# A change to a kernel

A Trainium2 kernel in Tile. Each change is traced through the code before it is run; then its result is given, and at the end why.

## The inputs

From the reference program:

~~~python
kernel_name = 'mk_xattn_ffn_d1_seqx_r4_3b9cda'
~~~

The reference program's inputs, by name, type and shape:

~~~text
x: float32 [8, 256, 512]
ctx_2048: float32 [8, 256, 512]
mask_Bx1x2048_fk1: float32 [8, 1, 512]
L0_xattn_Wq: float32 [256, 256]
L0_xattn_bq: float32 [256]
L0_xattn_Wk: float32 [256, 256]
L0_xattn_bk: float32 [256]
L0_xattn_Wv: float32 [256, 256]
L0_xattn_bv: float32 [256]
L0_ffn_router_w: float32 [8, 512]
L0_ffn_shared_gate: float32 [352, 512]
L0_ffn_shared_up: float32 [352, 512]
L0_ffn_shared_down: float32 [512, 352]
L0_ffn_w_gate: float32 [8, 352, 512]
L0_ffn_w_up: float32 [8, 352, 512]
L0_ffn_w_down: float32 [8, 512, 352]
~~~

## The kernel

This version passes the check below. Parts that the changes do not touch are left out, as marked.

~~~python
from collections import deque
from contextlib import ExitStack
import concourse.bass as bass
import concourse.tile as tile
from concourse import mybir
from concourse.masks import make_identity, make_upper_triangular
from concourse._compat import with_exitstack
F32 = mybir.dt.float32
BF16 = mybir.dt.bfloat16
I32 = mybir.dt.int32
AF = mybir.ActivationFunctionType
ALU = mybir.AluOpType
AX = mybir.AxisListType
PSUM = bass.MemoryType.PSUM
P = 128
B, C, T = 8, 256, 512
HEADS, HD = 16, 16
E, I = 8, 352
NKC = T // P
ICH = [(0, 128), (128, 128), (256, 96)]
ECH = [(0, 128), (128, 128), (I - 128, 128)]
BIG = 1.0e6
EPS = 1e-5
# ... lines 24 to 33 stand in the diff
    tc: tile.TileContext,
    x: bass.AP,
    src: bass.AP,
    mask: bass.AP,
    Wq: bass.AP,
    bq: bass.AP,
    Wk: bass.AP,
# ... lines 41 to 51 left out
):
    nc = tc.nc
    ctx.enter_context(tc.manual_schedule())
    def pool(name, bufs, **kw):
        return ctx.enter_context(tc.tile_pool(name=name, bufs=bufs, **kw))
    const = pool("const", 1)
    wts = pool("wts", 1)
    one = pool("one", 1)
    two = pool("two", 2)
    three = pool("three", 3)
# ... lines 62 to 64 left out
    dram = pool("dram", 1, space=bass.MemoryType.DRAM)
# ... lines 66 to 68 left out
    ring = deque([1, 2, 0])
    def bank(shape, dt, name, own=False):
        ring.rotate(-1)
        i = 0 if own else ring[-1]
        if i == 0:
            return ps_m.tile(shape, dt, tag="long", name=name, bufs=1)
        if i in (3, 4):
            return ps_s.tile(shape, dt, tag=f"s{i - 2}", name=name)
        if i == 5:
            return ps_av.tile(shape, dt, tag="av", name=name)
        return ps_m.tile(shape, dt, tag="mm", name=name)
    turn = [0]
    def evacuate(dst, ps):
        turn[0] ^= 1
        if turn[0]:
            nc.vector.tensor_copy(dst, ps)
        else:
            nc.scalar.copy(dst, ps)
    BESIDE = [False]
    def multiply(ps, weights, moving, **flags):
        m = weights.shape[-1]
        step = 32 if BESIDE[0] else P
# ... lines 91 to 93 left out
    S = {}
    def load_batch(b):
        mb = one.tile([P, T], F32, tag="mb", name=f"mb{b}")
# ... lines 97 to 103 left out
        S[b] = {"x": xt}
    def load_square(W, queue=nc.scalar):
        nat = five.tile([P, 2, C], F32, tag="acc", name="wnat")
        queue.dma_start(out=nat, in_=W.rearrange("(o p) c -> p o c", p=P))
        return nat
    S[0] = {
        "x": three.tile([P, 2, T], F32, tag="x", name="x0"),
        "mb": one.tile([P, T], F32, tag="mb", name="mb0"),
        "ctx": one.tile([P, 2, T], F32, tag="ctx", name="ctx0"),
    }
# ... lines 114 to 139 left out
    rank = const.tile([P, E], F32, name="rank")
    identb = const.tile([P, P], BF16, name="identb")
    before = const.tile([P, P], BF16, name="before")
    onesb = const.tile([P, P], BF16, name="onesb")
    base0 = const.tile([P, E], F32, name="base0")
    upto = const.tile([P, E, E], F32, name="upto")
# ... lines 146 to 152 stand in the diff
    for i in range(2):
        HZ.append(const.tile([P, I], BF16, name=f"hz{i}"))
    bvb = const.tile([P, C], F32, name="bvb")
    NM = []
# ... lines 157 to 173 stand in the diff
        before.append(i)
    terms = const.tile([P, 2, 2, NG // 2], F32, name="terms")
# ... lines 176 to 205 left out
        for kc in range(2):
# ... lines 207 to 216 left out
        for kc in range(NKC):
# ... lines 218 to 222 left out
            nat = five.tile([P, T], F32, tag="acc", name="wnat")
            nc.sync.dma_start(out=nat[:n, :], in_=W[i0 : i0 + n, :])
            def go():
                pt = ps_m.tile([P, NKC, P], F32, tag="mm", name="pt")
                for kc in range(NKC):
                    nc.tensor.transpose(pt[:, kc, :n], nat[:n, kc * P : (kc + 1) * P], ident[:n, :n])
                nc.scalar.copy(dst[:, :, i0 : i0 + n], pt[:, :, :n])
            return go
        def down_rows(W, dst, hc):
            nat = five.tile([P, I], F32, tag="acc", name="wnat")
            nc.sync.dma_start(out=nat, in_=W[hc * P : (hc + 1) * P, :])
            def go():
                pt = ps_m.tile([P, 3, P], F32, tag="mm", name="pt")
                for ic, (i0, n) in enumerate(ICH):
                    nc.tensor.transpose(pt[:n, ic, :], nat[:, i0 : i0 + n], ident)
                cols = slice(hc * P, (hc + 1) * P)
                nc.scalar.copy(dst[:, 0:2, cols], pt[:, 0:2, :])
                nc.scalar.copy(dst[: ICH[2][1], 2, cols], pt[: ICH[2][1], 2, :])
# ... lines 241 to 247 left out
        todo = list(of(shared_gate, shared_up, shared_down, sguT, sdT))
        ahead = deque()
# ... lines 250 to 286 left out
            s["xm"] = one.tile([P, 2, T], F32, tag="xm", name=f"xm{b}")
        xm = s["xm"]
        mv, rs = s["stats", i]
        nc.gpsimd.tensor_scalar(xm[:, i, :], s["x"][:, i, :], mv[:, 0:1], rs, ALU.subtract, ALU.mult)
        nc.gpsimd.tensor_mul(xm[:, i, :], xm[:, i, :], s["mb"])
# ... lines 292 to 299 left out
        ps = ps_m.tile([P, C], F32, tag="mm", name="psv")
# ... lines 301 to 311 left out
        product, rows = project_v(b, sc)
        for kc in range(2):
            product(kc)
        rows()
    QK = {}
    EXTRA = {}
    def extra_rows(G, side, engine, which=(0, 1)):
# ... lines 319 to 326 left out
                    engine.tensor_scalar(t, S[b]["mb"], at, be, ALU.mult, ALU.add)
# ... lines 328 to 331 left out
        ps = ps_m.tile([P, T], F32, tag="mm", name="psk" if side else "psq")
# ... lines 333 to 345 left out
    def row_max(G, tci, half, tag="s1", later=False):
        q, k = QK[G]
        ps = ps_s.tile([P, 2, T], F32, tag=tag, name=tag)
# ... lines 349 to 362 left out
        q, _ = QK[0]
        ps = ps_m.tile([P, T], F32, tag="mm", name="psn")
# ... lines 365 to 368 left out
        q, _ = QK[G]
        turned = two.tile([P, 32], F32, tag="nmt", name="nmt")
        nc.vector.transpose(turned, NM[G % 2])
        def go():
            r = HD * (1 - G % 2) + 2
            for i in range(4):
                (nc.scalar if G == last - 1 and i % 2 else nc.sync).dma_start(
                    out=q[r : r + 97 : 32, :].rearrange("j (c i t) -> i j c t", i=4, t=32)[i],
                    in_=turned[32 * i : 32 * i + 16, :],
                )
# ... lines 379 to 381 left out
    def exp_scores(G, sc, half, tag="s2"):
        q, k = QK[G]
        if (G, sc) not in ET:
            ET[G, sc] = {}
        ps = ps_s.tile([P, 2, T], F32, tag=tag, name="s2")
# ... lines 387 to 424 left out
    def divide(G):
        b, g = divmod(G, NG)
        c, a = divmod(g, 2)
        u = UT.pop(G)
        if a == 0:
            OT[b, c] = one.tile([P, BLOCKS, 2, HD], F32, tag="O", name=f"O{G}")
        rd = two.tile([P, BLOCKS, 1], F32, tag="rd16", name="rd")
        nc.vector.reciprocal(rd[:, :, 0], u[:, :, 1 - a, 0])
        nc.vector.tensor_mul(rd[:, :, 0], rd[:, :, 0], mturn[:, b * BLOCKS : (b + 1) * BLOCKS])
        nc.vector.tensor_mul(OT[b, c][:, :, a, :], u[:, :, a, :], rd.to_broadcast([P, BLOCKS, HD]))
    def residual(b, tt, engine=nc.gpsimd):
        s = S[b]
        acc = five.tile([P, T], F32, tag="acc", name=f"acc{b}_{tt}")
        nc.vector.transpose(acc, OT.pop((b, tt)).rearrange("p n o d -> p (n o d)"))
        engine.tensor_add(acc, acc, s["x"][:, tt, :])
        s["acc", tt] = acc
    def token_stats(b, tt):
        S[b]["tstats", tt] = norm_stats(S[b]["acc", tt])
    def token_norm(b, tt, engine=nc.gpsimd):
        s = S[b]
        acc = s["acc", tt]
        mv, rs = s.pop(("tstats", tt))
        xn = one.tile([P, T], F32, tag="rd", name="xn")
        engine.tensor_scalar(xn, acc, mv[:, 0:1], rs, ALU.subtract, ALU.mult)
        engine.tensor_add(acc, acc, xn)
        s["xn", tt] = xn
    LATE = {}
    def late(tag, n=4):
        if tag not in LATE:
            LATE[tag] = one.tile([P, n, T], BF16, tag=tag, name="late_" + tag)
        return LATE[tag]
    def turn_tokens(b, tt):
        s = S[b]
        xn = s.pop(("xn", tt))
        if tt == 0:
            s["xT"] = two.tile([P, NKC, C], F32, tag="xT", name=f"xT{b}")
        ps = ps_m.tile([P, NKC, P], F32, tag="mm", name="pst")
        for kc in range(NKC):
# ... lines 463 to 480 stand in the diff
        both = one.tile([P, 2, n, E], F32, tag=f"r{n}_hit", name="hit")
        t = {}
        def sm(nm, k=E, dt=F32):
            t[nm] = one.tile([P, n, k], dt, tag=f"r{n}_" + nm, name=nm)
            return t[nm]
        def logits():
            ps = ps_m.tile([P, n, E], F32, tag="mm", name="psr")
            for i, tt in enumerate(tts):
                cols = slice(tt * P, (tt + 1) * P)
# ... lines 490 to 500 left out
        def shift():
# ... lines 502 to 512 left out
        def hit(i):
            t[i] = both[:, i]
            nc.vector.tensor_tensor(t[i], t["w" if i == 0 else "left"], wide(t["best"]), ALU.is_equal)
        def ranked(i):
            nc.vector.tensor_mul(t[i], t[i], rank2)
        def first(i):
            nc.vector.reduce_max(sm("first", 1)[:, :, 0], t[i], axis=AX.X)
        def only(i):
# ... lines 521 to 532 stand in the diff
            nc.vector.tensor_copy(sm("comb16", dt=BF16), t["w"])
        def parts():
            t["part"] = part = one.tile([P, 2, n, E], F32, tag=f"r{n}_part", name="part")
            nc.vector.scalar_tensor_tensor(part, both, 0.5, of_choice(t["comb16"]), ALU.mult, ALU.mult)
        def shares():
            t["who"] = who = two.tile([P, 2, n, 2], F32, tag=f"r{n}_who", name="who")
# ... lines 539 to 550 stand in the diff
        def count():
            h16 = t["h16"]
            t["ps"] = ps = ps_m.tile([P, n + 1, E], F32, tag="mm", name="psc")
# ... lines 554 to 565 left out
        def rows():
            t["part"] = part = one.tile([P, 2, n, E], F32, tag=f"r{n}_part", name="part")
            nc.vector.tensor_mul(part, both, of_choice(t["row"]))
# ... lines 569 to 571 left out
        def put_rows(i, c):
            t["at", i, c] = at = two.tile([P, 1], I32, tag=f"r{i}{c}_at", name="at")
# ... lines 574 to 582 left out
        of = lambda f, i: lambda: f(i)
        pick = lambda i: [of(best, i), of(hit, i), of(ranked, i)]
        chain = [
            logits, largest, shift, total, share_of, weights, *pick(0),
            of(first, 0), of(only, 0), left, *pick(1), of(first, 1), of(only, 1),
        ]
# ... lines 589 to 687 stand in the diff
        def numbers(what, n, engine, top):
            why = "experts and rows are bounded where they are counted"
            _, v = nc.values_load_multi_w_load_instructions(
                what[0:1, 0:n], engines=(engine,), min_val=0, max_val=top,
# ... lines 692 to 720 stand in the diff
                        start=(kc == 0), stop=(kc == NKC - 1),
                    )
            th = two.tile([P, I], F32, tag="th", name="eth")
            nc.scalar.activation(th, pg, AF.Tanh, scale=0.5)
# ... lines 725 to 756 stand in the diff
                if t < end:
                    todo.append((1.3, lambda t=t: gate_up_of(t)))
                if first + 2 <= t:
                    todo.append((0.7, lambda t=t: down_of(t - 2)))
# ... lines 761 to 772 stand in the diff
            [four.tile([P, T], F32, tag=tag, name="again") for tag in "qk" for _ in range(3)]
        )
        for _ in range(3):
            e = three.tile([P, 2, T], F32, tag="e", name="again2")
            room.extend(e[:, i, :] for i in range(2))
        byrow = zs.rearrange("(r c) t -> r c t", c=2)
        Z = []
        def rooms(pool, tag, n, tiles=1):
            for _ in range(tiles):
                z = pool.tile([P, n, 2, T], BF16, tag=tag, name="z_" + tag)
                Z.extend(z[:, j] for j in range(n))
        def all_rooms():
# ... lines 785 to 793 stand in the diff
        def results(n):
# ... lines 795 to 811 stand in the diff
        n = ICH[2][1]
        more = E if b < B - 1 else 0
        def product(ps, m, ic, more=0):
            i0, n = ICH[ic]
            return [
                lambda kc=kc: multiply(
                    ps, sguT[:, m, kc, i0 : i0 + n + more], s["xT"][:, kc, :], start=(kc == 0), stop=(kc == NKC - 1)
# ... lines 819 to 825 left out
        def first(ic=slice(0, 2)):
            nc.vector.scalar_tensor_tensor(t["h"][:, ic, :], t["th"][:, ic, :], 1.0, t[1][:, ic, :], ALU.add, ALU.mult)
# ... lines 828 to 833 left out
        def last():
# ... lines 835 to 840 left out
        def part(m, ic):
# ... lines 842 to 844 left out
        def fine(begin, end=None):
            todo = []
            def go(kc):
                if kc == 0:
                    todo.extend(begin())
                todo[kc]()
                if kc == NKC - 1 and end:
                    end()
            return [(0.43, lambda kc=kc: go(kc)) for kc in range(NKC)]
# ... lines 854 to 871 stand in the diff
                if halfway:
                    cols = slice((ic - 1) * T // 2, ic * T // 2)
                else:
                    cols = slice(0, T)
                nc.vector.scalar_tensor_tensor(acc[:, cols], t["y"][:, cols], 0.5, acc[:, cols], ALU.mult, ALU.add)
                if ic == 2 and b < NB - 1:
# ... lines 878 to 896 stand in the diff
            + fine(lambda: part(1, 0)) + fine(lambda: part(1, 1), (lambda: first(1)) if own else first)
            + (
                [(0.43, lambda tt=tt, ic=ic, half=half: down(tt, ic, half))
                 for tt in range(2) for half in range(2) for ic in range(3)]
                if own else
# ... lines 902 to 908 stand in the diff
    SHARED = [
        (10, 1), (11, 3), *((n, 1) for n in range(12, 25)), (25, 2), (26, 1), *((n, 1) for n in range(29, 32)),
        *((STEPS + n, 1) for n in range(5)), (STEPS + 5, 2), (STEPS + 6, 1), (STEPS + 7, 3), (STEPS + 8, 1),
# ... lines 912 to 917 stand in the diff
        *((STEPS + n, 1) for n in range(12, 16)),
    ]
    def spread(plan, items, at):
        items = [go[1] if isinstance(go, tuple) else go for go in items]
        for n, count in at:
            while len(plan) <= n:
                plan.append([])
            for _ in range(count):
                plan[n].append(items.pop(0))
        assert not items
    def busy(n, into=None):
        for _ in range(n):
# ... lines 930 to 938 left out
    s0["xm"] = one.tile([P, 2, T], F32, tag="xm", name="xm0")
# ... lines 940 to 944 left out
    def scaled(i):
        nc.scalar.mul(s0["xm"][:, i, :], s0["xm"][:, i, :], s0["stats", i][1])
# ... lines 947 to 949 left out
    ps = ps_m.tile([P, T], F32, tag="mm", name="psm")
    nc.tensor.matmul(ps, top, mrow, start=True, stop=True)
# ... lines 952 to 965 left out
    nc.vector.tensor_scalar(s0["xm"][:, 1, :], s0["xm"][:, 1, :], s0["stats", 1][1], None, ALU.mult)
# ... lines 967 to 973 left out
    for kc in range(2):
# ... lines 975 to 987 left out
    nc.gpsimd.tensor_copy(identb, ident)
    make_upper_triangular(nc, before, 1.0, diag=False)
    nc.gpsimd.memset(onesb, 1.0)
    nc.gpsimd.memset(upto, 0.0)
    for e in range(E):
        nc.gpsimd.memset(base0[:, e : e + 1], float(ROWS * e))
        nc.gpsimd.memset(upto[:, e, : e + 1], 1.0)
# ... lines 995 to 1003 stand in the diff
    mcol = const.tile([P, B * 4], F32, name="mcol")
    mturn = const.tile([P, B * BLOCKS], F32, name="mturn")
    mwide = two.tile([P, 4, 32], F32, tag="th", name="mwide")
    nc.sync.dma_start(
        out=mwide, in_=mask.rearrange("b o (n t) -> (b o n) t", t=32).rearrange("p (o t) -> p o t", o=1).to_broadcast([P, 4, 32])
# ... lines 1009 to 1011 left out
    for r in range(8):
# ... lines 1013 to 1027 left out
        elif r == 5:
# ... lines 1029 to 1032 left out
    best()
    casts, turns = expert_weights()
# ... lines 1035 to 1041 stand in the diff
        r0, r1 = (NS * part // PIECES, NS * (part + 1) // PIECES + (i == E * PIECES - 1))
        nc.sync.dma_start(
            out=xs[e * ROWS + r0 * P : e * ROWS + r1 * P, :].rearrange("(n p) t -> p n t", p=P),
            in_=blank.rearrange("p (o t) -> p o t", o=1).to_broadcast([P, r1 - r0, T]),
        )
        if i == 0:
            nc.sync.dma_start(out=whose.rearrange("(p n) w -> p n w", p=P), in_=nobody)
    clears = [(1.0, lambda i=i: clear(i)) for i in range(E * PIECES)]
    FFN = {
# ... lines 1051 to 1057 stand in the diff
        21: [(0, 0), (0, 1), (0, 2)], 23: [(1, 0), (1, 1)], 24: [(1, 2)],
        27: [(2, 0), (2, 1), (2, 2), (3, 0)], 28: [(3, 1), (3, 2)],
# ... lines 1060 to 1063 left out
    def project_pair(G):
        at = 8 * (G - 2)
# ... lines 1066 to 1068 left out
        def part(n, side, kc):
            def go():
                if kc == 0:
                    sides[side] = project_qk(G, side)
                sides[side][0](kc)
            put(n, go)
        def rows(n, side, a):
# ... lines 1076 to 1096 left out
    for G in range(2, last, 2):
        project_pair(G)
    for b in range(B):
        plan = later + [[] for _ in range(STEPS - len(later))]
# ... lines 1101 to 1112 left out
        if 0 < b < B - 1:
            spread(plan, route(b - 1), ROUTE)
            units, early = shared_units(b - 1, True)
            spread(plan, units, SHARED)
            plan[28].append(early)
        elif b == B - 1:
            units, early = shared_units(b - 1, True)
            spread(plan, units[:24], SOONER)
# ... lines 1121 to 1135 stand in the diff
            G = NG * b + g
            for h in range(8):
                st, half = divmod(h, 2)
                short = G == 0 and h < 6
                R = 8 * (G + 1) + h + LEAD - short
                if (G or h) and R // 8 < last:
                    row_max(R // 8, (R % 8) // 2, R % 2)
                largest = take_max(G + 1) if h == 7 - LEAD and G + 1 < last and not short else None
                final = R // 8 >= last
# ... lines 1145 to 1157 left out
                    attend(G - 1, NSTEP - 1)
                if largest:
# ... lines 1160 to 1174 stand in the diff
                            LATER[8 * G + n] = (lambda do=do, pb=pb, tt=pg // 2: do(pb, tt)), do
                    if LATER.get(8 * G + h, (0, turn_tokens))[1] is not turn_tokens:
                        LATER.pop(8 * G + h)[0]()
                n = 8 * g + h
                if b + 2 < B:
# ... lines 1180 to 1217 left out
    tiles, units = deque(tiles), deque(units)
    def some(todo, n):
        for _ in range(min(n, len(todo))):
# ... lines 1221 to 1273 stand in the diff
    "L0_ffn_router_w", "L0_ffn_shared_gate", "L0_ffn_shared_up", "L0_ffn_shared_down",
    "L0_ffn_w_gate", "L0_ffn_w_up", "L0_ffn_w_down",
]
_OUTS = [((B, C, T), "float32")]
def kernel(**inputs):
# ... lines 1279 to 1285 left out
    for name in _INS:
        a = _np.ascontiguousarray(inputs[name])
        arrays[f"in_{name}_dram"] = a
        args.append(nc.dram_tensor(f"in_{name}_dram", a.shape, _mybir.dt.from_np(a.dtype), kind="ExternalInput").ap())
    for i, (shape, dtype) in enumerate(_OUTS):
        dt = _mybir.dt.from_np(_np.dtype(dtype))
        args.append(nc.dram_tensor(f"out_{i}_dram", shape, dt, kind="ExternalOutput").ap())
# ... lines 1293 to 1297 left out
~~~

## The check

Each version is built for the chip and then run in the instruction-level simulator with its race detector on. The run must end, and the outputs must be finite and agree with the reference within bounds. A version can fail by a data race, a semaphore race, a deadlock, NaN or inf, wrong values, a read of memory that it has not written, or a refusal by the build. The simulator fills memory that was never written with NaN and refuses most reads of bytes that still belong to an earlier tile. Tile gives a tile its slot at its first write; tiles of one tag take their slots in the order in which the code first writes them, while other ready work may be reordered; a deadlock over slots is found when the kernel is built.

## Change 1, to the kernel above

~~~diff
--- before.py
+++ after.py
@@ -24,10 +24,14 @@
 NG = 4
 NSTEP = 4
 NB = B - 1
-NS = 2 * B - 1
+NS = 2 * B
 ROWS = NS * P
-NOWHERE = 1 << 20
+NOWHERE = 2 * ROWS
 NT = 2 * NS + E - 1
+SURE = 2 * 2 * NB - (E - 1)
+SIZES = (SURE, NT - SURE)
+STARTS = (0, SURE)
+SCALE = 2 * P
 @with_exitstack
 def xattn_ffn_kernel(
     ctx: ExitStack,
@@ -146,7 +150,7 @@
     eights = const.tile([P, 8], F32, name="eights")
     thirds = const.tile([P, 3], F32, name="thirds")
     ncol = const.tile([P, 1], F32, name="ncol")
-    tv = const.tile([P, NT], F32, name="tv")
+    tv = const.tile([P, max(SIZES)], F32, name="tv")
     place0 = const.tile([P, 2, 2], F32, name="place0")
     twice = const.tile([P, P], BF16, name="twice")
     HZ = []
@@ -157,17 +161,21 @@
     for i in range(2):
         nm = const.tile([P, 32], F32, name=f"nm{i}")
         NM.append(nm)
-    xs = dram.tile([P * P, T], BF16, name="xs")
+    xs = dram.tile([SCALE * P, T], BF16, name="xs")
     whose = dram.tile([E * ROWS + P, 2], F32, name="whose")
     gu16 = dram.tile([E, 2, I, T], BF16, name="gu16")
     d16 = dram.tile([E, T, I], BF16, name="d16")
     zs = dram.tile([2 * ROWS, T], BF16, name="zs")
     ACC = [[dram.tile([P, T], F32, name=f"accd{b}_{tt}") for tt in range(2)] for b in range(NB - 1)]
-    scattered = {}
+    scattered, FETCHED, LATE_ROWS = {}, [], []
     def scatter(to, rows, what, **bounds):
         i = nc.gpsimd.indirect_dma_start(
             to[:, :], bass.IndirectOffsetOnAxis(ap=rows, axis=0), what, None, **bounds
         ).ins
+        for j in FETCHED if to is xs else ():
+            tc.declare_no_dep(i, j, reason="these tiles hold rows of other batches alone")
+        if to is xs and FETCHED:
+            LATE_ROWS.append(i)
         before = scattered.setdefault(to.name, [])
         for j in before:
             tc.declare_no_dep(i, j, reason="no row is written twice")
@@ -463,18 +471,14 @@
             nc.tensor.transpose(ps[:, kc, :], xn[:, kc * P : (kc + 1) * P], ident)
         cols = slice(tt * P, (tt + 1) * P)
         nc.scalar.copy(s["xT"][:, :, cols], ps)
-        if (b, tt) == (B - 1, 1):
-            s["xTb"] = late("xm")[:, 0, :].rearrange("p (k n) -> p k n", n=P)
-            nc.vector.tensor_copy(s["xTb"], ps)
-        else:
-            s["xn", tt] = xn
-            if b == B - 1:
-                round_tokens(b, tt, nc.vector)
+        s["xn", tt] = xn
+        if b == B - 1:
+            round_tokens(b, tt, nc.vector)
     def round_tokens(b, tt, engine=nc.gpsimd):
         s = S[b]
         s["xnb", tt] = three.tile([P, T], BF16, tag="xnb", name="xnb")
         engine.tensor_copy(s["xnb", tt], s.pop(("xn", tt)))
-    def route(b, tts=(0, 1), sort=True, rows_first=False):
+    def route(b, tts=(0, 1), rows_first=False):
         n = len(tts)
         wide = lambda t: t.to_broadcast([P, n, E])
         rank2 = rank.rearrange("p (o e) -> p o e", o=1).to_broadcast([P, n, E])
@@ -521,12 +525,6 @@
             nc.vector.tensor_tensor(t[i], t[i], wide(t["first"]), ALU.is_equal)
         def left():
             nc.vector.scalar_tensor_tensor(sm("left"), t[0], -2.0, t["w"], ALU.mult, ALU.add)
-        def combine():
-            nc.vector.tensor_add(t[0], t[0], t[1])
-            comb16 = sm("comb16", dt=BF16)
-            nc.vector.tensor_mul(comb16, t["w"], t[0])
-            S[b]["comb"] = sm("comb")
-            nc.vector.tensor_copy(t["comb"], comb16)
         def of_choice(x):
             return x.rearrange("p (o t) e -> p o t e", o=1).to_broadcast([P, 2, n, E])
         def rounded():
@@ -539,12 +537,12 @@
             nc.vector.reduce_sum(who[:, :, :, 1], t["part"], axis=AX.X)
         def names():
             nc.vector.tensor_scalar(
-                t["who"][:, :, :, 0], place0[:, :, tts[0] : tts[0] + n], float(2 * b * C), None, ALU.add
+                t["who"][:, :, :, 0], place0[:, :, tts[0] : tts[0] + n], float(2 * b * C - NOWHERE), None, ALU.add
             )
         def name(i, c):
             k = tts[0] + i
             nc.gpsimd.tensor_scalar(
-                t["who"][:, c, i, :1], place0[:, c, k : k + 1], float(2 * b * C), None, ALU.add
+                t["who"][:, c, i, :1], place0[:, c, k : k + 1], float(2 * b * C - NOWHERE), None, ALU.add
             )
         def chosen():
             nc.vector.tensor_add(sm("h16", dt=BF16), t[0], t[1])
@@ -589,99 +587,129 @@
         places = [count, counted, rows, place]
         names_of = [rounded, parts, shares]
         each = lambda f: [lambda i=i, c=c: f(i, c) for i in range(n) for c in range(2)]
-        if not sort:
-            return chain + [combine]
         if rows_first:
             return chain + [chosen] + places + each(put_rows), names_of + each(put_names)
         return chain[:6] + [rounded] + chain[6:] + names_of[1:] + [names, chosen] + places + each(put)
-    PACKED = (NT + 7) // 8
-    THIRDS = (NT + 2) // 3
     NEXT = [base0]
     M = {}
-    def expert_map():
+    def expert_map(part):
+        count = SIZES[part]
+        packed8, packed3 = (count + 7) // 8, (count + 2) // 3
         sm = lambda nm, n: one.tile([P] + n, F32, tag="m_" + nm, name=nm)
         t = {}
         row8 = lambda x: x.rearrange("p (o e) -> p o e", o=1)
         col = lambda x: x.rearrange("p (n o) -> p n o", o=1)
-        def tiles():
+        def held():
             n = t["n"] = sm("n", [E])
             nc.vector.tensor_sub(n, NEXT[0], base0)
-            full = sm("wide", [E, NS])
+        def scaled():
+            nc.vector.tensor_scalar(t["n"], t["n"], 1.0 / P, -1.0 if part == 0 else 0.0, ALU.mult, ALU.add)
+        def over():
+            t["full"] = full = sm("wide", [E, NS])
             thr = row8(tv[:, :NS]).to_broadcast([P, E, NS])
-            nc.vector.tensor_scalar(n, n, 1.0 / P, None, ALU.mult)
-            nc.vector.tensor_tensor(full, col(n).to_broadcast([P, E, NS]), thr, ALU.is_gt)
-            nc.vector.reduce_sum(n, full, axis=AX.X)
+            nc.vector.tensor_tensor(
+                full, col(t["n"]).to_broadcast([P, E, NS]), thr, ALU.is_ge if part == 0 else ALU.is_gt
+            )
+        def tiles():
+            nc.vector.reduce_sum(t["n"], t["full"], axis=AX.X)
+            if part == 1:
+                nc.vector.tensor_sub(t["n"], t["n"], M["done"])
+        def upto_each():
+            t["part"] = sm("part", [E, E])
+            nc.vector.tensor_mul(t["part"], upto, row8(t["n"]).to_broadcast([P, E, E]))
         def ends():
-            part = sm("part", [E, E])
-            nc.vector.tensor_mul(part, upto, row8(t["n"]).to_broadcast([P, E, E]))
             t["end"] = end = sm("end", [E])
-            nc.vector.reduce_sum(end, part, axis=AX.X)
+            nc.vector.reduce_sum(end, t["part"], axis=AX.X)
+        def shifts():
             t["shift"] = shift = sm("shift", [E])
-            nc.vector.tensor_sub(shift, end, t["n"])
+            nc.vector.tensor_sub(shift, t["end"], t["n"])
+            if part == 1:
+                nc.vector.tensor_sub(shift, shift, M["done"])
             nc.vector.scalar_tensor_tensor(shift, shift, float(P), base0, ALU.mult, ALU.subtract)
         def passed():
-            t["past"] = past = sm("wide", [NT, E - 1])
+            t["past"] = past = sm("wide", [count, E - 1])
             nc.vector.tensor_tensor(
-                past, row8(t["end"][:, : E - 1]).to_broadcast([P, NT, E - 1]),
-                col(tv).to_broadcast([P, NT, E - 1]), ALU.is_le,
+                past, row8(t["end"][:, : E - 1]).to_broadcast([P, count, E - 1]),
+                col(tv[:, :count]).to_broadcast([P, count, E - 1]), ALU.is_le,
             )
         def experts():
-            e = t["e"] = sm("e", [PACKED, 8])
+            e = t["e"] = sm("e", [packed8, 8])
             nc.vector.memset(e, 0.0)
-            nc.vector.reduce_sum(e.rearrange("p a i -> p (a i)")[:, :NT], t["past"], axis=AX.X)
-        def packed_experts():
-            e = t["e"]
-            nc.vector.tensor_mul(e, e, row8(eights).to_broadcast([P, PACKED, 8]))
-            M["e"] = ei = one.tile([P, PACKED], I32, tag="m_ei", name="ei")
-            p = sm("p", [PACKED])
-            nc.vector.reduce_sum(p, e, axis=AX.X)
-            nc.vector.tensor_copy(ei, p)
+            nc.vector.reduce_sum(e.rearrange("p a i -> p (a i)")[:, :count], t["past"], axis=AX.X)
         def rows():
             step = sm("step", [E - 1])
             nc.vector.tensor_sub(step, t["shift"][:, 1:], t["shift"][:, : E - 1])
             past = t["past"]
-            nc.vector.tensor_mul(past, past, row8(step).to_broadcast([P, NT, E - 1]))
-            r3 = sm("r", [THIRDS, 3])
+            nc.vector.tensor_mul(past, past, row8(step).to_broadcast([P, count, E - 1]))
+        def row_of():
+            r3 = t["r3"] = sm("r", [packed3, 3])
             nc.vector.memset(r3, 0.0)
-            r = M["r"] = r3.rearrange("p a i -> p (a i)")[:, :NT]
-            nc.vector.reduce_sum(r, past, axis=AX.X)
-            nc.vector.scalar_tensor_tensor(r, tv, float(P), r, ALU.mult, ALU.subtract)
-            nc.vector.tensor_scalar(r, r, float(E * ROWS), None, ALU.min)
-            packed = sm("r3", [THIRDS, 3])
-            nc.vector.tensor_mul(packed, r3, row8(thirds).to_broadcast([P, THIRDS, 3]))
-            p = sm("p3", [THIRDS])
+            r = M["r", part] = r3.rearrange("p a i -> p (a i)")[:, :count]
+            nc.vector.reduce_sum(r, t["past"], axis=AX.X)
+        def bounded():
+            r = M["r", part]
+            nc.vector.scalar_tensor_tensor(r, tv[:, :count], float(P), r, ALU.mult, ALU.subtract)
+            nc.vector.tensor_scalar(r, r, t["shift"][:, :1], float(E * ROWS), ALU.subtract, ALU.min)
+        def packed_rows():
+            packed = sm("r3", [packed3, 3])
+            nc.vector.tensor_mul(packed, t["r3"], row8(thirds).to_broadcast([P, packed3, 3]))
+            p = sm("p3", [packed3])
             nc.vector.reduce_sum(p, packed, axis=AX.X)
-            M["row"] = ri = one.tile([P, THIRDS], I32, tag="m_ri", name="ri")
+            M["row", part] = ri = one.tile([P, packed3], I32, tag="m_ri", name="ri")
             nc.vector.tensor_copy(ri, p)
-        return [tiles, ends, passed, experts, rows], [packed_experts]
+        def packed_experts():
+            e = t["e"]
+            nc.vector.tensor_mul(e, e, row8(eights).to_broadcast([P, packed8, 8]))
+            M["e", part] = ei = one.tile([P, packed8], I32, tag="m_ei", name="ei")
+            p = sm("p", [packed8])
+            nc.vector.reduce_sum(p, e, axis=AX.X)
+            nc.vector.tensor_copy(ei, p)
+        def covered():
+            M["done"] = done = sm("done", [E])
+            nc.vector.tensor_scalar(t["end"], t["end"], float(SURE), None, ALU.min)
+            nc.vector.tensor_copy(done, t["end"])
+            nc.vector.tensor_sub(done[:, 1:], done[:, 1:], t["end"][:, : E - 1])
+        return (
+            [held, scaled, over, tiles, upto_each, ends, shifts, passed, experts, rows, row_of, bounded, packed_rows],
+            [packed_experts] + [covered] * (part == 0),
+        )
     def expert_tiles():
         XT, HT = {}, {}
         AHEAD = 3
-        ROW, EIGHT = [], []
+        ROW, EIGHT, NAMES = ([], []), ([], []), {}
+        of_part = lambda t: (1, t - SURE) if t >= SURE else (0, t)
         def fetch(t):
             if t >= NT:
                 return
-            if t == 0:
-                ROW.extend(numbers(M["row"], THIRDS, mybir.EngineType.SP, P**3 - 1))
-            v = ROW[t // 3]
-            row = (v // P ** (t % 3)) % P * P if t % 3 else v % P * P
+            part, i = of_part(t)
+            if i == 0:
+                ROW[part].extend(
+                    numbers(M["row", part], (SIZES[part] + 2) // 3, mybir.EngineType.SP, SCALE**3 - 1)
+                )
+            v = ROW[part][i // 3]
+            row = (v // SCALE ** (i % 3)) % SCALE * P if i % 3 else v % SCALE * P
             XT[t] = late("ctx")[:, t % 4, :].rearrange("p (k n) -> p k n", n=P)
-            nc.sync.dma_start_transpose(out=XT[t], in_=xs[bass.ds(row, P), :])
-        def whom():
-            n = E * NS + 1
+            i = nc.sync.dma_start_transpose(out=XT[t], in_=xs[bass.ds(row, P), :]).ins
+            if part == 0:
+                for j in LATE_ROWS:
+                    tc.declare_no_dep(i, j, reason="this tile holds rows of other batches alone")
+                FETCHED.append(i)
+        def whom(part):
             rows = one.tile([P, P, 2], F32, tag="m_rows", name="rows")
-            nc.gpsimd.dma_start(out=rows[:n], in_=whose.rearrange("(n p) w -> n p w", p=P))
-            pick = one.tile([P, NT], F32, tag="m_pick", name="pick")
-            nc.vector.tensor_scalar(pick[:n], M["r"][:n], ncol[:n], None, ALU.is_equal)
+            nc.gpsimd.dma_start(out=rows, in_=whose[: P * P].rearrange("(n p) w -> n p w", p=P))
+            pick = one.tile([P, SIZES[part]], F32, tag="m_pick", name="pick")
+            nc.vector.tensor_scalar(pick, M["r", part], ncol, None, ALU.is_equal)
             def go():
-                ps = bank([P, 2, NT], F32, "pwho")
+                n = SIZES[part]
+                ps = bank([P, 2, n], F32, "pwho")
                 for w in range(2):
-                    nc.tensor.matmul(ps[:, w], rows[:n, :, w], pick[:n], start=True, stop=True)
-                M["to"] = to = one.tile([P, NT], I32, tag="m_to", name="to")
-                nc.vector.tensor_copy(to, ps[:, 0])
-                M["weight"] = weight = one.tile([P, NT], F32, tag="m_weight", name="weight")
+                    nc.tensor.matmul(ps[:, w], rows[:, :, w], pick, start=True, stop=True)
+                to = one.tile([P, n], I32, tag=f"m_to{part}", name="to")
+                nc.vector.tensor_scalar(to, ps[:, 0], float(NOWHERE), None, ALU.add)
+                weight = one.tile([P, n], F32, tag=f"m_weight{part}", name="weight")
                 nc.vector.tensor_copy(weight, ps[:, 1])
-            M["whom"] = go
+                NAMES[part] = to, weight
+            M["whom", part] = go
         flat = lambda W: W.rearrange("p e a b c -> p (e a b c)" if len(W.shape) == 5 else "p e a b -> p (e a b)")
         GU, DN = (2 * NKC * I, flat(guT)), (3 * T, flat(dT))
         FIRST = {}
@@ -692,29 +720,27 @@
                 skip_runtime_bounds_check_because=why,
             )
             return v
-        def experts():
-            EIGHT.extend(numbers(M["e"], PACKED, mybir.EngineType.PE, 8**8 - 1))
+        def experts(part):
+            EIGHT[part].extend(numbers(M["e", part], (SIZES[part] + 7) // 8, mybir.EngineType.PE, 8**8 - 1))
         def weights_of(t, W, n, at):
             per, cols = W
-            if t >= NT:
-                at += (t - NT) * per
-                return cols[:, at : at + n]
             if (t, per) not in FIRST:
                 find(t, per)
             return cols[:, bass.ds(FIRST[t, per] + at, n)]
         def find(t, per):
-            v, i = EIGHT[t // 8], t % 8
+            part, i = of_part(t)
+            v, i = EIGHT[part][i // 8], i % 8
             first = nc.tensor.to_reg(((v // 8**i) % 8 if i else v % 8) * per)
             FIRST[t, per] = nc.tensor.snap(
                 first, min_val=0, max_val=(E - 1) * per, guaranteed_mod_val=0, out_of_modulus=per
             )
         def gate_up_of(t):
-            xT = XT.pop(t) if t < NT else S[B - 1]["xTb"]
+            xT = XT.pop(t)
             pg = bank([P, I], F32, "eg")
             pu = bank([P, I], F32, "eu")
             for m, ps in ((0, pg), (1, pu)):
                 for kc in range(NKC):
-                    if (m, kc) == (1, NKC - 1) and 0 < t <= NT:
+                    if (m, kc) == (1, NKC - 1) and 0 < t:
                         find(t - 1, DN[0])
                     nc.tensor.matmul(
                         ps, xT[:, kc, :], weights_of(t, GU, I, (m * NKC + kc) * I),
@@ -725,32 +751,21 @@
             nc.vector.scalar_tensor_tensor(HZ[t % 2], th, 1.0, pu, ALU.add, ALU.mult)
             fetch(t + AHEAD)
         def turn_h(t):
-            ps = bank([P, 3, P], BF16 if t < NT else F32, "pht")
+            ps = bank([P, 3, P], BF16, "pht")
             for ic, (i0, n) in enumerate(ECH):
-                h = HZ[t % 2][:, i0 : i0 + n]
-                if t < NT:
-                    nc.tensor.transpose(ps[:, ic, :], h, identb)
-                else:
-                    nc.tensor.matmul(ps[:, ic, :], h, M["diag"][:, t - NT, :], start=True, stop=True)
+                nc.tensor.transpose(ps[:, ic, :], HZ[t % 2][:, i0 : i0 + n], identb)
             HT[t] = two.tile([P, 3, P], BF16, tag="hT", name="hT")
-            if t < NT:
-                evacuate(HT[t], ps)
-            else:
-                nc.scalar.copy(HT[t], ps)
+            evacuate(HT[t], ps)
         def down_of(t):
             ht = HT.pop(t)
-            if t == NT:
-                M["sum"] = bank([P, T], F32, "sum", True)
-            ps = bank([P, T], F32, "ey") if t < NT else M["sum"]
+            ps = bank([P, T], F32, "ey")
             for ic in range(3):
-                nc.tensor.matmul(
-                    ps, ht[:, ic, :], weights_of(t, DN, T, ic * T),
-                    start=(t <= NT and ic == 0), stop=(t < NT and ic == 2),
-                )
-            if t < NT:
-                y = (late("mb", 2)[:, t % 5, :] if t % 5 < 2 else late("xm")[:, t % 5 - 1, :])
-                nc.scalar.activation(y, ps, AF.Copy, scale=M["weight"][:, t : t + 1])
-                scatter(zs, M["to"][:, t : t + 1], y, bounds_check=2 * ROWS - 1, oob_is_err=False)
+                nc.tensor.matmul(ps, ht[:, ic, :], weights_of(t, DN, T, ic * T), start=(ic == 0), stop=(ic == 2))
+            part, i = of_part(t)
+            to, weight = NAMES[part]
+            y = (late("mb", 2)[:, t % 5, :] if t % 5 < 2 else late("xm")[:, t % 5 - 1, :])
+            nc.scalar.activation(y, ps, AF.Copy, scale=weight[:, i : i + 1])
+            scatter(zs, to[:, i : i + 1], y, bounds_check=2 * ROWS - 1, oob_is_err=False)
         def stream(first, end):
             todo = []
             for t in range(first, end + 2):
@@ -761,12 +776,7 @@
                 if first + 1 <= t <= end:
                     todo.append((0.2, lambda t=t: turn_h(t - 1)))
             return todo
-        def weighted():
-            M["diag"] = diag = one.tile([P, E, P], BF16, tag="u", name="diag")
-            for e in range(E):
-                nc.vector.tensor_scalar(diag[:, e, :], identb, S[B - 1]["comb"][:, 0, e : e + 1], None, ALU.mult)
-            nc.gpsimd.tensor_scalar(twice, identb, 2.0, None, ALU.mult)
-        return lambda: [fetch(t) for t in range(AHEAD)], whom, experts, weighted, stream(0, NT + E)
+        return lambda: [fetch(t) for t in range(AHEAD)], whom, experts, stream(0, NT)
     def give_back():
         halves = [(b, tt) for b in range(B) for tt in range(2)][:NS]
         room = deque(
@@ -785,9 +795,8 @@
             rooms(two, "V", 3, 2)
             rooms(three, "extra", 1, 3)
             rooms(two, "xT", 2)
-            rooms(three, "x", 2)
+            rooms(three, "x", 2, 2)
             rooms(five, "acc", 1)
-            rooms(one, "O", 1)
         def again(b, tt):
             S[b]["acc", tt] = a = room.popleft()
             nc.gpsimd.dma_start(out=a, in_=ACC[b][tt])
@@ -795,17 +804,27 @@
             if not Z:
                 all_rooms()
             nc.sync.dma_start(out=Z[n], in_=byrow[n * P : (n + 1) * P])
+        def give(n):
+            b, tt = halves[n]
+            nc.sync.dma_start(out=out[b, tt * P : (tt + 1) * P, :], in_=S[b]["acc", tt])
         def add(n, c):
             b, tt = halves[n]
             a = S[b]["acc", tt]
             nc.vector.tensor_add(a, a, Z[n][:, c, :])
             if c == 1:
-                nc.sync.dma_start(out=out[b, tt * P : (tt + 1) * P, :], in_=a)
+                give(n)
+        def add_both(n):
+            b, tt = halves[n]
+            a = S[b]["acc", tt]
+            ps = bank([P, T], F32, "pz")
+            for c in range(2):
+                nc.tensor.matmul(ps, identb, Z[n][:, c, :], start=(c == 0), stop=(c == 1))
+            nc.vector.tensor_add(a, a, ps)
+            give(n)
         n = range(NS)
         return (
             deque(lambda of=of: again(*of) for of in halves[: 2 * (NB - 1)]),
-            deque(lambda i=i: results(i) for i in n), deque(lambda i=i, c=c: add(i, c) for i in n[:-1] for c in range(2)),
-            lambda c: Z[NS - 1][:, c, :],
+            deque(lambda i=i: results(i) for i in n), add, add_both, lambda n, c: Z[n][:, c, :],
         )
     def shared_units(b, own):
         s, t = S[b], {}
@@ -854,18 +873,15 @@
         def down(tt, ic, half=None):
             i0, n = ICH[ic]
             if ic == 0 and not half:
-                if b < B - 1 or tt == 0:
-                    t["y"] = bank([P, T], F32, "psy", own and b < NB - 1)
-                else:
-                    t["y"] = M["sum"]
-                if b == B - 1 and tt == 0:
-                    for c in range(2):
-                        nc.tensor.matmul(t["y"], twice, own_results(c), start=(c == 0), stop=False)
+                t["y"] = bank([P, T], F32, "psy", own and b < NB - 1)
             cols = slice(None) if half is None else slice(half * T // 2, (half + 1) * T // 2)
             multiply(
                 t["y"][:, cols], t["h"][:n, ic, tt * P : (tt + 1) * P], sdT[:n, ic, cols],
-                start=(ic == 0 and b < B - 1), stop=(ic == 2),
+                start=(ic == 0), stop=(ic == 2 and b < B - 1),
             )
+            if b == B - 1:
+                t["y", tt] = t["y"]
+                return
             halfway = own and tt == 1 and b < NB - 1
             if half == 1 and (ic == 2 or ic == 1 and halfway):
                 acc = s["acc", tt]
@@ -878,19 +894,17 @@
                     nc.sync.dma_start(out=ACC[b][tt], in_=acc)
             elif ic == 2 and half is None:
                 acc = s["acc", tt]
-                if b == B - 1 and tt == 0:
-                    for i, queue in enumerate((nc.sync, nc.scalar)):
-                        cols = slice(i * T // 2, (i + 1) * T // 2)
-                        nc.vector.scalar_tensor_tensor(
-                            acc[:, cols], t["y"][:, cols], 0.5, acc[:, cols], ALU.mult, ALU.add
-                        )
-                        queue.dma_start(out=out[b, tt * P : (tt + 1) * P, cols], in_=acc[:, cols])
-                    return
                 nc.vector.scalar_tensor_tensor(acc, t["y"], 0.5, acc, ALU.mult, ALU.add)
                 if b < NB - 1:
                     nc.sync.dma_start(out=ACC[b][tt], in_=acc)
-                if b == B - 1:
-                    nc.sync.dma_start(out=out[b, tt * P : (tt + 1) * P, :], in_=acc)
+        def final(tt):
+            acc, y = s["acc", tt], t["y", tt]
+            for c in range(2):
+                nc.tensor.matmul(y, twice, own_results(2 * b + tt, c), start=False, stop=(c == 1))
+            for i, queue in enumerate((nc.sync, nc.scalar)):
+                cols = slice(i * T // 2, (i + 1) * T // 2)
+                nc.vector.scalar_tensor_tensor(acc[:, cols], y[:, cols], 0.5, acc[:, cols], ALU.mult, ALU.add)
+                queue.dma_start(out=out[b, tt * P : (tt + 1) * P, cols], in_=acc[:, cols])
         units = (
             fine(lambda: rest(0)) + fine(lambda: rest(1), last)
             + fine(lambda: part(0, 0)) + fine(lambda: part(0, 1), gate)
@@ -902,7 +916,7 @@
                 [(0.86, lambda tt=tt, ic=ic: down(tt, ic)) for tt in range(2) for ic in range(3)]
             )
         )
-        return (units, lambda: first(0)) if own else units
+        return (units, lambda: first(0)) if own else (units, final)
     last = B * NG
     LEAD = 2
     STEPS = 8 * NG
@@ -912,6 +926,11 @@
         (STEPS + 9, 1),
     ]
     SOONER = [(n, 1 + n % 2 * 2) for n in range(10, 22)]
+    FIRST_ROWS = [
+        (15, 2), (16, 2), (17, 1), (18, 2), (19, 2), (20, 2), (21, 3), (22, 4), (24, 8),
+    ]
+    ROW_MAP = [(24, 3), (25, 10)]
+    FETCH_AT = 25
     ROUTE = [
         (17, 1), (18, 1), (19, 1), (20, 2), (21, 1), (22, 2), (24, 2), (25, 2), (26, 1), (27, 2), (28, 1),
         (29, 3), (31, 2), (STEPS + 1, 1), (STEPS + 9, 1), (STEPS + 10, 1), (STEPS + 11, 2),
@@ -995,9 +1014,9 @@
     for i in range(8):
         nc.gpsimd.memset(eights[:, i : i + 1], float(8**i))
     for i in range(3):
-        nc.gpsimd.memset(thirds[:, i : i + 1], float(P ** (i - 1)))
+        nc.gpsimd.memset(thirds[:, i : i + 1], float(SCALE**i) / P)
     nc.gpsimd.iota(ncol, [[0, 1]], channel_multiplier=P, allow_small_or_imprecise_dtypes=True)
-    nc.gpsimd.iota(tv, [[1, NT]], channel_multiplier=0, allow_small_or_imprecise_dtypes=True)
+    nc.gpsimd.iota(tv, [[1, max(SIZES)]], channel_multiplier=0, allow_small_or_imprecise_dtypes=True)
     nc.gpsimd.iota(place0, [[1, 2], [2 * P, 2]], channel_multiplier=2, allow_small_or_imprecise_dtypes=True)
     mnat = five.tile([B * 4, P], F32, tag="acc", name="mnat")
     nc.sync.dma_start(out=mnat, in_=mask.rearrange("b o (c p) -> (b o c) p", p=P))
@@ -1035,7 +1054,7 @@
     blank = three.tile([P, T], BF16, tag="xnb", name="blank")
     nc.gpsimd.memset(blank, 0.0)
     nobody = five.tile([P, E * NS + 1, 2], F32, tag="acc", name="nobody")
-    nc.gpsimd.memset(nobody, float(NOWHERE))
+    nc.gpsimd.memset(nobody, 0.0)
     PIECES = 4
     def clear(i):
         e, part = divmod(i, PIECES)
@@ -1051,7 +1070,7 @@
         0: {4: residual, 6: token_stats, 7: token_norm, 9: turn_tokens, 14: round_tokens},
         2: {6: residual, 7: token_stats, 8: token_norm, 9: turn_tokens, 10: round_tokens},
     }
-    LAST_FFN = {2: residual, 3: token_stats, 5: turn_tokens}
+    LAST_FFN = {3: residual}
     LATER, NEWV = {}, {}
     SPARE.update({(last - 2, 3, 0): "x", (last - 1, 1, 0): "x", (last - 1, 3, 0): "V"})
     V_AT = {
@@ -1121,15 +1140,14 @@
             plan[20].append(early)
             units = units[24:]
             first_rows, first_names = route(b - 1, rows_first=True)
-            last_rows, last_names = route(b, (0,), rows_first=True)
-            row_map, expert_numbers = expert_map()
-            fetch, whom, experts, weighted, tiles = expert_tiles()
-            spread(plan, first_rows, [
-                (15, 3), (16, 2), (17, 1), (18, 2), (21, 5), (22, 5), (23, 8),
-            ])
-            spread(plan, last_rows, [(22, 1), (23, 2), (24, 14), (26, 7)])
-            plan[26] += row_map + [fetch] + first_names[3:] + last_names + expert_numbers
-            plan[25] += first_names[:3]
+            row_map, expert_numbers = expert_map(0)
+            fetch, whom, experts, tiles = expert_tiles()
+            spread(plan, first_rows, FIRST_ROWS)
+            spread(plan, row_map, ROW_MAP)
+            plan[FETCH_AT] += first_names[:3] + expert_numbers + [fetch] + first_names[3:]
+            plan[28] += [lambda: whom(0)]
+            plan[29] += [lambda: divide(last - 2)]
+            plan[30] += [lambda: token_stats(b, 0)]
         later = plan[STEPS:]
         plan = plan[:STEPS]
         for g in range(NG):
@@ -1160,15 +1178,12 @@
                     largest()
                 if G > 0:
                     pb, pg = divmod(G - 1, NG)
-                    ahead = b == pb == B - 1 and pg == 1
-                    if h == 1 - ahead:
+                    if h == 1:
                         turn_sums(G - 1)
-                    if h == 2 - ahead and G < last - 1:
+                    if h == 2 and G < last - 1:
                         divide(G - 1)
-                    if ahead:
-                        if h == 4:
-                            token_norm(pb, 0, nc.vector)
-                        elif h in LAST_FFN:
+                    if b == pb == B - 1 and pg == 1:
+                        if h in LAST_FFN:
                             LAST_FFN[h](pb, 0)
                     elif pg % 2 == 1 and h == 3:
                         for n, do in FFN[g].items():
@@ -1221,53 +1236,64 @@
             go = todo.popleft()
             (go[1] if isinstance(go, tuple) else go)()
     attend(last - 1, NSTEP - 1)
-    divide(last - 2)
     turn_sums(last - 1)
     ring.extend([3, 4, 5])
-    some(units, 4)
+    experts(0)
+    some(tiles, 1)
     divide(last - 1)
-    some(units, 2)
-    residual(B - 1, 1, nc.vector)
-    token_stats(B - 1, 1)
-    whom()
-    experts()
-    some(units, 6)
-    some(tiles, 3)
-    M["whom"]()
-    some(tiles, 3)
-    again, results, adds, own_results = give_back()
+    some(tiles, 2)
+    M["whom", 0]()
+    again, results, add, add_both, own_results = give_back()
+    names = []
+    def last_names():
+        for go in names:
+            go()
+    AT = {
+        2: lambda: token_norm(B - 1, 0, nc.vector),
+        3: lambda: turn_tokens(B - 1, 0),
+        4: lambda: residual(B - 1, 1, nc.vector),
+        5: lambda: token_stats(B - 1, 1),
+        6: lambda: token_norm(B - 1, 1, nc.vector),
+        7: lambda: turn_tokens(B - 1, 1),
+        17: lambda: whom(1),
+        18: lambda: M["whom", 1](),
+        19: lambda: experts(1),
+    }
+    short = deque()
     n = 2
-    while n <= NT:
+    while tiles:
         some(tiles, 3)
-        n += 1
-        if n == 6:
-            token_norm(B - 1, 1, nc.vector)
-        elif n == 8:
-            turn_tokens(B - 1, 1)
-            short = deque(route(B - 1, (1,), sort=False) + [weighted])
-        elif n > 9:
-            some(short, 2)
+        if n in AT:
+            AT[n]()
+        if n == 8:
+            rows, names = route(B - 1, rows_first=True)
+            row_map, expert_numbers = expert_map(1)
+            short.extend(rows + row_map + expert_numbers + names)
+        if n > 7:
+            some(short, 5)
         if n % 3 == 0 and again:
             again.popleft()()
+        n += 1
     assert not short and not again
-    todo = shared_units(B - 1, False)
-    by = lambda n, todo: [
-        (sum(us for us, _ in todo[i : i + n]), lambda fs=todo[i : i + n]: [f() for _, f in fs])
-        for i in range(0, len(todo), n)
-    ]
-    tiles = list(tiles)
-    todo = tiles[:3] + by(4, todo[:24]) + tiles[3:] + by(3, todo[27:]) + by(3, todo[24:27])
-    done, due = 0.0, 7.0
-    ring.remove(0)
-    for i, (us, go) in enumerate(todo):
+    nc.gpsimd.tensor_scalar(twice, identb, 2.0, None, ALU.mult)
+    while results:
+        results.popleft()()
+    more, final = shared_units(B - 1, False)
+    fill = [go for _, go in units] + [go for _, go in more]
+    done, due, n = 0.0, 5.0, 0
+    for i, go in enumerate(fill):
         go()
-        done += us
-        if i == 0:
-            while results:
-                results.popleft()()
-        while adds and (done > due or i >= len(todo) - 3):
-            due += 0.5 if i < 9 else 1.0
-            adds.popleft()()
+        done += 0.43 if i < 36 else 0.86
+        while n < 2 * NB and (done > due or i == len(fill) - 1):
+            if n % 3 == 2:
+                add(n, 0)
+                add(n, 1)
+            else:
+                add_both(n)
+            due += 1.0
+            n += 1
+    for tt in range(2):
+        final(tt)
 _INS = [
     "x", "ctx_2048", "mask_Bx1x2048_fk1",
     "L0_xattn_Wq", "L0_xattn_bq", "L0_xattn_Wk", "L0_xattn_bk", "L0_xattn_Wv", "L0_xattn_bv",
~~~

### Trace

**1. The diff in order.**
- Constants: `NS` 15→16, so `ROWS`=2048 and `NT`=39. `SURE`=28-7=21, `SIZES`=(21,18), `NOWHERE`=4096, `SCALE`=256.
- `tv` gets 21 columns. `xs` gets 32768 rows. `scatter` gains dependency exemptions against `FETCHED`.
- `turn_tokens` and `route`: the unsorted dense path for the last half batch is gone. Names are stored minus `NOWHERE`.
- `expert_map(part)` runs twice over tags `m_*`. `expert_tiles` keeps `ROW`, `EIGHT` and `NAMES` per part, and the dense tiles past `NT` are removed.
- `give_back`: `add`, `add_both`, 16 results. `shared_units`: `final` closes batch 7 in PSUM.
- Plans: `FIRST_ROWS`, `ROW_MAP`, `FETCH_AT`. `nobody` becomes zeros.
- Tail: the `AT` table, `short` drained five at a time, and a new fill loop.

**2. Tile counts.** Seven batches give 7·512=3584 pairs, which is 28 tiles. Eight experts lose at most 7 partial tiles, so at least 21 are full. All 4096 pairs need at most 32+7=39 tiles. Both constants are right.

**3. Packing of rows.** Is an idle row of `E*ROWS`=16384 representable? 16384/128=128 is below 256. Three digits reach at most 128·65536+128·256+128, about 8.4M, which is under 2^24 and so exact in fp32. The largest slice starts at 255·128 and ends at 32768, the size of `xs`. Rows 16384 to 16511 are cleared through the `+ (i == E * PIECES - 1)` term. This closes.

**4. Map arithmetic.** Part 0 compares n/P-1 with `is_ge`, a floor. Part 1 uses n/P with `is_gt`, a ceiling, then subtracts `M["done"]`. `covered` clips `end` only after `shifts` and `passed` have used it, and before part 1 overwrites anything. The shift of part 1 also subtracts `done`, so its first tile for an expert starts after the covered ones.

**5. Exempted dependencies.** Can a part 0 fetch meet a batch 7 scatter? Part 0 tiles are full before batch 7, and batch 7 rows land past each expert's count. The exemption is added only under `if part == 0`, so part 1 fetches still wait for the late scatters.

**6. Plan lengths.** `chain` has 6+3+2+1+3+2=17 entries. Adding `chosen`, 4 places and 4 `put_rows` makes 26. `FIRST_ROWS` sums 2+2+1+2+2+2+3+4+8=26. `row_map` has 13 entries and `ROW_MAP` gives 3+10. Neither assertion in `spread` fires. In the plan all of `first_names` runs at step 25, before `whom(0)` at 28, so part 0 has its names.

**7. Tail tile stream.** Before the loop, `some(tiles, 1)` and `some(tiles, 2)` run gate_up 0, gate_up 1 and turn 0. Trip n then runs gate_up n, down n-2 and turn n-1. There are 117 items in all, so n runs from 2 to 39. At n=18, `gate_up_of(18)` calls `fetch(21)`, which needs `M["row", 1]`. `experts(1)` at 19 precedes `gate_up_of(21)`. `again` holds 12 items and multiples of 3 from 3 to 39 number 13. Fine so far.

**8. Draining of `short`.** At n=8, `short.extend(rows + row_map + expert_numbers + names)` adds 26+13+1+7=47 items. The one in `expert_numbers` is right, because `[covered] * (part == 0)` is empty for part 1. The seven names are `rounded, parts, shares` and four `put_names`.

`some(short, 5)` runs from n=8 in the same trip:
- end of n=8: 5 items
- end of n=12: 25 items
- end of n=13: 30 items
- end of n=15: 40 items, so `packed_rows` (item 39) and `packed_experts` (item 40) are done and `fetch(21)` is served
- end of n=16: 45 items
- n=17: items 46 and 47

**9. Is `whose` complete when part 1 reads it?** Within a trip, `if n in AT: AT[n]()` comes before `some(short, 5)`. At n=17 `AT[17]` is `whom(1)`, and it issues `nc.gpsimd.dma_start(out=rows, in_=whose[: P * P]...)` with only 45 items traced. Items 41 to 43 are the three computing steps, 44 and 45 are `put_names(0,0)` and `(0,1)`, and 46 and 47 are `put_names(1,0)` and `(1,1)`. The last two are emitted after the read. Their body is left out, but `whose` receives the token names and weights, and the sort order separates `put_rows` from `put_names`.

Could another call supply them? `last_names` would run the list `names`, but no printed line calls it, and `AT` does not name it. Dependencies follow the order of the code, so the late scatters wait for the read and not the reverse. No race results: the read gets the old contents on every schedule.

**10. Consequence.** The old contents come from `nc.gpsimd.memset(nobody, 0.0)`, so name 0 and weight 0. `tensor_scalar(to, ps[:, 0], float(NOWHERE), ...)` turns name 0 into 4096, beyond `bounds_check=2 * ROWS - 1`=4095, and the row is skipped. The names missed are those of batch 7, half 1, both choices: 3584+256+2p+c-4096. So `zs` rows 3840 to 4095 get no write from any down tile. Part 0 cannot write them, since it holds only batches 0 to 6. No printed line initialises `zs`.

`results(15)` loads `byrow[15*128 : 16*128]`, exactly those rows. `final(1)` multiplies them by `twice` into the PSUM of half 1. Never-written memory is NaN in the simulator, so NaN enters through the matmul, then `acc`, then `out[7]`.

**11. Remaining places.** `ps[:, w]` with `start=True` twice in one bank: the Trainium skill's PSUM page says `first_mm` clears bits and not data, and nothing accumulates across the two, so this is safe. `final` opens with `start=False` onto groups begun by `start=(ic == 0)`.

Fill: 12+30=42 items. `done` is 15.48 after 36 items, so eleven adds are out. The last three follow items 36, 37 and 38 (16.34, 17.2, 18.06). Between the two y banks only two `add_both` banks are taken, so the six-place ring does not return to a held one. `Z` gets 6+3+2+4+1=16 entries from `all_rooms`, one for each of the 16 results.

`nobody` is 129·2·4=1032 bytes in a 2048-byte slot. In batch 7, `divide(last - 2)` at step 29 follows `turn_sums` at step 25.

**12. Weighing.** Rows, maps, exemptions and PSUM use hold. The certain fault is the order at n=17: `whom(1)` reads `whose` two name scatters early. Destinations of one half batch are dropped and unwritten `zs` rows are loaded. Every access is ordered, so the expected sign is NaN on the way to the output. Reporting it as an unwritten read is the nearest alternative.

Verdict before the run: it produces NaN or inf (chance of passing: 8 in 100).

### Result

The version produced NaN or inf.

~~~text
NonfiniteError: zs_149 has 131072 nan elements, 100%
~~~

## Trying a fix

Steps 8 to 10 found it. The 131072 NaN elements of `zs_149`, 100%, are 256 rows of 512, exactly one `results(n)` load; step 10 gives `results(15)`. Both `put_names` of half 1 must precede `whom(1)`; the unused `last_names` can supply that at 16.

~~~diff
--- before.py
+++ after.py
@@ -1256,4 +1256,5 @@
         6: lambda: token_norm(B - 1, 1, nc.vector),
         7: lambda: turn_tokens(B - 1, 1),
+        16: last_names,
         17: lambda: whom(1),
         18: lambda: M["whom", 1](),
@@ -1269,5 +1270,5 @@
             rows, names = route(B - 1, rows_first=True)
             row_map, expert_numbers = expert_map(1)
-            short.extend(rows + row_map + expert_numbers + names)
+            short.extend(rows + row_map + expert_numbers)
         if n > 7:
             some(short, 5)
~~~

`short` now holds 40 items and is empty after n=15. `last_names` reads the rebound `names` and runs all seven items at 16, so `whom(1)` at 17 follows every scatter into `whose`. `fetch(21)` at 18 and `experts(1)` at 19 keep their places. No tile or bank is added. The remaining risk is a later fault in `final` or in the exempted dependencies that the NaN stopped from showing; passing is much likelier. Chance of passing: 90 in 100.

The patched version passed the check.

The run confirms that with all seven name steps traced in trip 16, ahead of `whom(1)`, the check passes; on a chip the patched version was not run. This cures the order itself. It gives up only the spreading of the names five per trip. That `put_names` fills `whose` rests on its left-out body. Moving `whom(1)` behind the last name would be another place to mend.

## Why change 1 failed

The deciding rule is how Tile tracks accesses: dependencies follow traced order, so a write traced after a read cannot feed it. Before the change, `plan[26]` held the last name steps and the tail called `whom()` after the whole plan. A chip would be harmed as well (not run): the same rows are skipped and old DRAM bytes are added to half 1 of `out[7]`.

The trace in hindsight. The forecast was right, and steps 8 to 10 decided it. Step 10 follows the NaN on to `out[7]`; the message already names `zs`, before that point. Step 9 rested on the left-out body of `put_names`, and the patched version, which runs the names one trip before the read, supports that reading. Step 11 counted 16 entries in `Z`; the patched version keeps that code and passes.

To carry over. When work drained a few items per trip feeds a call pinned to a fixed trip, count the items traced before that call, including whether it runs before or after the drain in its own trip.
